# A change to a kernel

A Trainium2 kernel in raw Bass. Each change is traced through the code before it is run; then its result is given, and at the end why.

## The inputs

From the reference program:

~~~python
kernel_name = 'mk_macaron_d1_jaxref_r8_a9ba8a'
_drawn_inputs = setup_inputs
def setup_inputs(seed: int=0):
    np.random.seed(seed)
    _w = jnp.asarray
    def _L0_attn_setup():
        import jax, jax.numpy as jnp
        import numpy as np
        NUM_HEADS = 16
        key = jax.random.key(seed)
        x = jax.random.normal(key, (4, 256, 128), dtype=jnp.float32)
        return {'x': x}
    _L0_attn_in = _L0_attn_setup()
    def _L0_ffn_setup():
        import jax, jax.numpy as jnp
        import numpy as np
        D_MODEL = 128
        NUM_EXPERTS = 8
        TOP_K = 2
        B, S = (4, 256)
        key = jax.random.key(seed)
        ks = jax.random.split(key, 7)
        scale_in = 1.0 / np.sqrt(D_MODEL)
        scale_hid = 1.0 / np.sqrt(2 * D_MODEL)
        return {'x': jax.random.normal(ks[0], (B, S, D_MODEL), dtype=jnp.float32), 'Wg': jax.random.normal(ks[1], (D_MODEL, NUM_EXPERTS), dtype=jnp.float32) * scale_in, 'bg': jnp.zeros((NUM_EXPERTS,), dtype=jnp.float32), 'W1': jax.random.normal(ks[2], (NUM_EXPERTS, D_MODEL, 2 * D_MODEL), dtype=jnp.float32) * scale_in, 'b1': jnp.zeros((NUM_EXPERTS, 2 * D_MODEL), dtype=jnp.float32), 'W2': jax.random.normal(ks[3], (NUM_EXPERTS, 2 * D_MODEL, D_MODEL), dtype=jnp.float32) * scale_hid, 'b2': jnp.zeros((NUM_EXPERTS, D_MODEL), dtype=jnp.float32)}
    _L0_ffn_in = _L0_ffn_setup()
    _d = {'L0_attn_x': _L0_attn_in['x'], 'L0_ffn_Wg': _L0_ffn_in['Wg'], 'L0_ffn_bg': _L0_ffn_in['bg'], 'L0_ffn_W1': _L0_ffn_in['W1'], 'L0_ffn_b1': _L0_ffn_in['b1'], 'L0_ffn_W2': _L0_ffn_in['W2'], 'L0_ffn_b2': _L0_ffn_in['b2']}
    _x0 = _d['L0_attn_x']
    _d['L0_attn_x'] = jax.random.normal(jax.random.fold_in(jax.random.key(seed), 1), (16, 512, 128), dtype=_x0.dtype)
    del _x0
    return _d
def setup_inputs(seed=0):
    import zlib
    import numpy as np
    out = dict(_drawn_inputs(seed))
    spreads = {'L0_ffn_bg': (0.0, 0.1), 'L0_ffn_b1': (0.0, 0.1), 'L0_ffn_b2': (0.0, 0.1)}
    factors = {}
    for name, (base, spread) in spreads.items():
        noise = np.random.default_rng([zlib.crc32(name.encode()), seed]).standard_normal(out[name].shape)
        drawn = base * np.exp(spread * noise) if base else spread * noise
        out[name] = jnp.asarray(drawn.astype(out[name].dtype))
    for name, factor in factors.items():
        out[name] = (out[name] * factor).astype(out[name].dtype)
    return out
~~~

## The kernel

This version passes the check below. Parts that the changes do not touch are left out, as marked.

~~~python
from contextlib import ExitStack
import concourse.bass as bass
import numpy as np
from concourse import mybir
P = 128
S, T, D = 16, 512, 128
J = T // P
E, F = 8, 256
C = F // P
TOPK = 2
AHEAD = 2
SMALL = 4
CHUNKS = 4
PAIR = E // CHUNKS
H, HD = 16, 8
Q = 4
G = H // Q
W = P // Q
UNITS = J * 2
RING = 6
SIDES = 2
EPS = 1e-5
CENTRED = float(T)
# ... lines 24 to 30 stand in the diff
JOBS = WHOLE + S - NJOBS[1]
SORTED = sum(NJOBS)
TILES = 2 * MOST + E - 1
TILE0 = 0, 2 * NJOBS[0] + E - 1, 2 * SORTED + 2 * (E - 1)
# ... lines 35 to 44 stand in the diff
PACE = 2, 4, 7, 8, 10, 12, 13, 16, 17, 20, 22, 24, 26, 27, 30, 32
LAST_SENDS = 2, 4, 6, 8, 10, 12, 14, 16
COLLECTS = [(1, 2, 1, 1, 1, 2, 1, 1)] * 5 + [(2, 2, 1, 1, 2, 2, 1, 1), (2, 2, 2, 2, 2, 0, 0, 0)]
ADDED = {(1, 1): 0, (1, 3): 1, (2, 0): 2, (2, 1): 3, (2, 7): 4, (3, 0): 5, (3, 5): 6, (3, 6): 7, (4, 3): 8, (4, 4): 9,
         (5, 1): 10, (5, 2): 11, (5, 7): 12, (6, 0): 13, (6, 4): 14, (6, 5): 15}
ADDS = 2, 5
LAST_ADDS = 2, 5, 6, 7
F32, F16, I32 = mybir.dt.float32, mybir.dt.float16, mybir.dt.int32
F32R = mybir.dt.float32r
ALU = mybir.AluOpType
ACT = mybir.ActivationFunctionType
AX = mybir.AxisListType
IDENT, TRI = 0, P
MINUS_HALF, EPSILON, MINUS_ONE = TRI + E * E, TRI + E * E + 1, TRI + E * E + 2
BELOW = TRI + E * E + 3
IDENT16 = BELOW + P // 2
BACKWARD = IDENT16 + P // 2
UPTO = BACKWARD + E
START = UPTO + E * E
STEPS = START + E
INDEX = STEPS + MOST
INDEXED = INDEX + TILES
NCONST = INDEXED + TILES
def constants():
    c = np.zeros((P, NCONST), np.float32)
    c[:, IDENT:IDENT + P] = np.eye(P)
# ... lines 71 to 76 left out
    c[:, BACKWARD:BACKWARD + E] = E - np.arange(E)
    c[:, UPTO:UPTO + E * E] = (np.arange(E)[None, :] <= np.arange(E)[:, None]).reshape(-1)
    c[:, START:START + E] = REGION * np.arange(E)
    c[:, STEPS:STEPS + MOST] = T * np.arange(MOST)
    c[:, INDEX:INDEX + TILES] = np.arange(TILES)
    c[:, INDEXED:INDEXED + TILES] = T * np.arange(TILES)
    return c
def reached(eng, sem, value):
    if not isinstance(value, int) or value > 0:
        eng.wait_ge(sem, value)
def seq_of(n):
    return n if n < WHOLE else n - WHOLE + NJOBS[1]
def sorted_seq(q):
    return WHOLE + q if q < GROUP[1] else q - GROUP[1]
def group_of(q):
    return int(q >= GROUP[1])
def tiles_of(t):
    return int(t >= TILE0[1])
def tile_at(t):
    return t - TILE0[tiles_of(t)]
def side(n):
    return (n + WHOLE) % 2
def uses(n):
    return len([k for k in range(n + 1) if side(k) == side(n)])
def before_on_side(n):
    return max([k for k in range(n) if side(k) == side(n)], default=-1)
# ... lines 103 to 113 stand in the diff
    return m % 3 if m < WHOLE * E else (m - WHOLE * E) % 3
def build(nc, x_in, wg_in, bg_in, w1_rows, b1_in, w2_rows, b2_in, const_in, gates_dram, sorted_rows, tile_rows, out):
    with ExitStack() as ctx:
        def sb(name, shape, dt=F32):
            return ctx.enter_context(nc.sbuf_tensor(name, shape, dt))
        def sem(name):
            return ctx.enter_context(nc.semaphore(name))
        def sems(name, n):
            return [sem(f"{name}_{k}") for k in range(n)]
        X = sb("X", [P, S * J * D])
        weights = sb("weights", [P, E, 4, F], F32R)
        WG = sb("WG", [P, W])
        WG_last = sb("WG_last", [P, E])
        b2T = sb("b2T", [P, E])
        K = sb("K", [P, NCONST])
        ones = sb("ones", [P, P])
        ones16 = sb("ones16", [P, P], F16)
        zeros = sb("zeros", [P, D])
        ident = K[:, IDENT:IDENT + P]
        below16 = K[:, BELOW:BELOW + P // 2].bitcast(F16)
        ident16 = K[:, IDENT16:IDENT16 + P // 2].bitcast(F16)
        backward = K[:, BACKWARD:BACKWARD + E].unsqueeze(1).to_broadcast([P, J, E])
        def const(n):
            return K[:, n:n + 1]
        stats, moments, vare, rstd = [{a: sb(a + name, shape) for a in ("f_", "a_", "r_")} for name, shape in (
            ("stats", [P, 2, J, 6]), ("moments", [P, 2, J, 2]), ("vare", [P, 2, J]), ("rstd", [P, 2, J]))]
        less, offset = [{a: sb(a + name, [P, 2, J]) for a in ("f_", "r_")} for name in ("less", "offset")]
        xn = sb("xn", [P, XNS, J, D])
# ... lines 142 to 152 left out
        gate = sb("gate", [P, J, E])
        high, low = sb("high", [P, 3, C, T], F32R), sb("low", [P, 3, C, T], F32R)
        sums = sb("sums", [P, 2, 2, T])
        acc, part = sums[:, 0, :, :], sums[:, 1, :, :]
        rlg = sb("rlg", [P, J, E])
        rtop = sb("rtop", [P, J])
        alike = sb("alike", [P, J, E])
        cand = sb("cand", [P, J, E])
        best = sb("best", [P, J])
        rest = sb("rest", [P, J, E])
        after = sb("after", [P, J])
        diff = sb("diff", [P, J])
        pick = sb("pick", [P, 2, TOPK, J, E])
        taken = sb("taken", [P, 2, 1 + J, E], F16)
        pos = sb("pos", [P, J, E])
        prod = sb("prod", [P, TOPK, J, E])
        slotf = sb("slotf", [P, MOST, TOPK, J])
        slot = sb("slot", [P, XNS, TOPK, J], I32)
        home = sb("home", [P, SORTED, TOPK, J], I32)
        second = sb("second", [P, 2, J])
        den = sb("den", [P, J])
        rinv = sb("rinv", [P, J])
        gates = sb("gates_sorted", [P, SORTED, TOPK, J])
        zrowf = sb("zrowf", [P, E])
        zrow = sb("zrow", [P, 2, E], I32)
# ... lines 178 to 188 stand in the diff
        needed = sb("needed", [P, TILES])
        which = sb("which", [P, TILES])
        whichf = sb("whichf", [P, TILES])
        row = sb("row", [P, 2, TILES], I32)
# ... lines 193 to 198 stand in the diff
        summed = sb("summed", [P, D])
        b2 = summed[0:E, :]
        cent = sb("cent", [P, J, D])
        square = sb("square", [P, J * H, HD])
        pairs = cent[:, :, :].rearrange("p j d -> p (j d)"), square[:, :, :].rearrange("p h i -> p (h i)")
        shift, homef = pairs[1][:, 0:SLOTS], pairs[1][:, SLOTS:2 * SLOTS]
        equal, before, tied, ranks = [pairs[k // 2][:, k % 2 * J * E * E:(k % 2 + 1) * J * E * E].rearrange(
            "p (j e f) -> p j e f", j=J, e=E) for k in range(4)]
        norms = sb("norms", [P, J * H])
        shared = sb("shared", [P, 2, T])
        kq = shared[:, :, :].rearrange("p u t -> p (u t)").bitcast(F16).rearrange("p (u k t) -> p u k t", u=2, k=2)
        gate_rows = shared[0:E, :, :]
        value = sb("value", [P, 2, SIDES, J, G // SIDES, Q, W])
        probs = sb("probs", [P, 4, 2, T])
# ... lines 213 to 222 stand in the diff
        recip = sb("recip", [P, SIDES, J * Q])
        normed = sb("normed", [P, SIDES, J * Q, HD])
        logit_rows = normed[:, :, :, :].rearrange("p r h i -> p (r h i)")[:, 0:P]
        ps = ctx.enter_context(nc.psum_tensor("ps", [P, 8, T], F32))
        PREP, TURN = 6, 7
        MIX, MISC = 6, 7
        TILE_BACK = 6
        def score_pair(n):
            return (n - PAUSE * UNITS) % 3 if n < PAUSE * UNITS else (n - PAUSE * UNITS + 1) % 3
        def score_banks(n):
            return slice(2 * score_pair(n), 2 * score_pair(n) + 2)
        def ring_at(n):
            return n % RING if n < PAUSE * UNITS else (n - PAUSE * UNITS) % RING
        def tile_pair(y, k):
            return (score_pair((S * G if y else PAUSE) * UNITS - 3) + k) % 3
        def tile_turn(t):
            return 2 * tile_pair(tiles_of(t), 0)
        def tile_output(t):
            return 2 * tile_pair(tiles_of(t), 0) + 1
        def tile_bank(t, c):
            return 2 * tile_pair(tiles_of(t), 1 + tile_at(t) % 2) + c
        def hidden_bank(m, c):
            return 2 * (score_pair(m % 2) if m < WHOLE * E else tile_pair(1, 2 - m % 2)) + c
        def output_bank(m):
            return 2 * (score_pair(2) if m < WHOLE * E else tile_pair(1, 0)) + m % 2
        misc16 = ps[:, MISC, :].bitcast(F16)
# ... lines 249 to 255 stand in the diff
 f_gturned f_gate_rows f_gates_stored f_gates_ahead_even f_gates_ahead_odd f_gates_rest_even f_gates_rest_odd
 f_vare a_vare r_vare f_stats f_hidden f_high f_low f_expert f_scaled f_summed f_back f_added
 r_stats r_mean r_rstd c_scaled
 r_xn r_turned r_xnT r_logits r_lg r_ranked r_diff r_taken r_run r_cleared
 r_counted r_pos r_placed r_slot r_exp r_weighed r_gate_one r_gates
 g_base g_zrowf g_zrow g_total g_count g_placed g_row g_home g_expert
 t_turned t_xh t_xl t_weights t_hidden t_high t_low t_expert t_y t_back t_out
 c_half c_added
# ... lines 264 to 270 stand in the diff
        tile_stored = sems("tile_stored", 2)
        gathered = sems("gathered", 2)
# ... lines 273 to 279 stand in the diff
        xs_out = out.rearrange("s (p j) d -> p s (j d)", j=J)
# ... lines 281 to 287 stand in the diff
            return a <= t < b
        def tiles_stored(eng, t):
            eng.wait_ge(tile_stored[0], 16 * ((t + 1) // 2))
            eng.wait_ge(tile_stored[1], 16 * (t // 2))
        @block.sync
        def _(sp):
            def load(s, n):
                sp.dma_start(X[:, s * J * D:(s + n) * J * D].rearrange("p (s c) -> p s c", s=n), xs_in[:, s:s + n]).then_inc(x_loaded(s), 16)
            def clear_tails(y):
                sp.wait_ge(sm["g_zrow"], y + 1)
                for e in range(E):
                    at = nc.sync.value_load(zrow[0:1, y, e:e + 1], min_val=0, max_val=ROWS - 2 * T)
                    sp.dma_start(sorted_rows[y][bass.ds(at, 2 * T), :].rearrange("(p a j) d -> p a (j d)", p=P, j=1),
                                 zeros[:, :].unsqueeze(1).to_broadcast([P, 2 * J, D])).then_inc(tail_cleared[y], 16)
            def load_tile(t):
                y = tiles_of(t)
                if t in TILE0:
                    sp.wait_ge(sm["g_row"], y + 1)
                    sp.wait_ge(tail_cleared[y], 16 * E)
                    for q in range(GROUP[y], GROUP[y + 1]):
                        sp.wait_ge(sent[q % XNS], 16 * TOPK * J * (q // XNS + 1))
                    reached(sp, sm["c_added"], GROUP[y])
                reached(sp, sm["t_turned"], t - 2)
                at = nc.sync.value_load(row[0:1, y, tile_at(t):tile_at(t) + 1], min_val=0, max_val=ROWS - T)
                sp.dma_start(tile_rows_in[:, t % 3, :],
                             sorted_rows[y][bass.ds(at, T), :].rearrange("(p j) d -> p (j d)", j=J)).then_inc(tile_in[t % 3], 16)
            def store_tile(t):
                sp.wait_ge(sm["t_out"], t + 1)
                at = tile_at(t) * T
                sp.dma_start(tile_rows[tiles_of(t)][at:at + T, :].rearrange("(p j) d -> p (j d)", j=J), tile_out[:, t % 2, :]).then_inc(tile_stored[t % 2], 16)
            def store(s):
                sp.dma_start(xs_out[:, bass.ds(s, 1)],
                             tokens(s).rearrange("p (s c) -> p s c", s=1)).then_inc(sm["stored"], 16)
            def store_whole(n):
                sp.wait_ge(sm["f_added"], n + 1)
                store(seq_of(n))
            def store_sorted(q):
                sp.wait_ge(sm["c_added"], q + 1)
                store(sorted_seq(q))
            def store_gates(n):
                sp.wait_ge(sm["f_gate_rows"], n + 1)
                sp.dma_start(gates_dram[side(n)], gate_rows[:, side(n), :]).then_inc(sm["f_gates_stored"], 16)
            def spread_part(n, e):
                u = side(n)
                if e == 0:
                    sp.wait_ge(sm["f_gates_stored"], 16 * (n + 1))
                sp.dma_start(gates_on_all[u][:, e:e + AHEAD, :], gates_dram[u:u + 1, e:e + AHEAD, :].to_broadcast(
                    [P, AHEAD, T])).then_inc(gates_ahead[u] if e == 0 else gates_rest[u], 16)
            def spread_gates(n):
                store_gates(n)
                for e in range(0, E, AHEAD):
                    spread_part(n, e)
            def sync_stream(a, b, at_slot):
                for t in range(a, a + 2):
                    load_tile(t)
                for i in stream(a, b):
                    if in_stream(i + 4, a + 2, b):
                        load_tile(i + 4)
                    if in_stream(i - 2, a, b):
                        store_tile(i - 2)
                    at_slot(i)
            def nothing(i):
                pass
            def second_stream(i):
                if i == TILE0[1] + 11:
                    store_gates(WHOLE)
                    sp.wait_ge(sm["a_turned"], S * G)
                if TILE0[1] + 12 <= i < TILE0[1] + 12 + E // AHEAD:
# ... lines 356 to 362 stand in the diff
                             w2_rows.rearrange("e (c p) d -> p e c d", c=C)[:, at]).then_inc(w2_in[q], 16)
            load(0, 1)
            load_last(0)
            sp.wait_ge(sm["set_up"], 1)
            sp.dma_start(WG[0:P - 1, 0:E], wg_in[0:P - 1, :]).then_inc(sm["small_in"], 16)
            sp.dma_start(WG_last[:, :], wg_in[P - 1:P, :].to_broadcast([P, E])).then_inc(sm["small_in"], 16)
            sp.dma_start(b2[:, :], b2_in).then_inc(sm["small_in"], 16)
            sp.dma_start(WG[P - 1:P, 0:E], bg_in.rearrange("(a e) -> a e", a=1)).then_inc(sm["small_in"], 16)
            load_last(1)
            load_w2(0)
            load_last(2)
            load(1, 1)
            load_last(3)
            load_w2(1)
# ... lines 377 to 382 stand in the diff
                spread_part(0, e)
            for n in range(1, WHOLE):
                if n == 1:
                    sp.wait_ge(sm["w1_low"], CHUNKS)
                    sp.wait_ge(sm["w2_low"], CHUNKS)
# ... lines 388 to 394 stand in the diff
            clear_tails(1)
            sync_stream(TILE0[1], TILE0[2], second_stream)
            for n in range(WHOLE + 1, JOBS):
                sp.wait_ge(sm["f_scaled"], (n - 1) * E)
                spread_gates(n)
                if n >= WHOLE + 2:
                    store_whole(n - 2)
                    store_sorted(GROUP[1] + n - WHOLE - 2)
            store_sorted(SORTED - 4)
            store_sorted(SORTED - 3)
            store_sorted(SORTED - 2)
            store_whole(JOBS - 2)
            store_sorted(SORTED - 1)
            store_whole(JOBS - 1)
            sp.wait_ge(sm["stored"], 16 * S)
        def norm_stats(dve, a, s, n, u):
            for j in range(J):
                nc.vector.bn_stats(stats[a][:, u, j, :], tokens(s, j, 1)).then_inc(sm[a + "stats"], 1)
            for j in range(J):
                dve.wait_ge(sm[a + "stats"], n * J + j + 1)
                ins = nc.vector.bn_aggr(moments[a][:, u, j, :], stats[a][:, u, j, :])
            ins.then_inc(sm[a + "mean"], 1)
        def norm_rows(dve, a, s, n, u, into, free):
            dve.wait_ge(sm[a + "mean"], n + 1)
            dve.wait_ge(sm[a + "rstd"], 2 * n + 1 if a in offset else n + 1)
# ... lines 420 to 434 left out
        def each(column):
            return const(column).to_broadcast([P, J])
# ... lines 437 to 450 left out
        def ffn_turn(pe, n):
            pe.wait_ge(sm["f_xn"], n + 1)
            reached(pe, sm["f_xl"], n)
            if n == 0:
                pe.wait_ge(sm["set_up"], 2)
# ... lines 456 to 469 left out
        def ffn_logits(pe, n):
            pe.wait_ge(sm["f_xnT"], n + 1)
            reached(pe, sm["f_gate_rows"], n)
            if n == 0:
                pe.wait_ge(sm["wg_set"], 1)
# ... lines 475 to 483 left out
        def ffn_turn_gates(pe, n):
            pe.wait_ge(sm["f_gate"], n + 1)
            pe.wait_ge(sm["f_lg"], n + 1)
            if n < WHOLE and early_at(n - 2) is not None:
                pe.wait_ge(sm["r_lg"], early_at(n - 2) + 1)
            if n < WHOLE and early_at(n - 3) is not None:
                pe.wait_ge(sm["r_pos"], early_at(n - 3) + 1)
# ... lines 491 to 495 left out
        def ffn_back(pe, n):
# ... lines 497 to 499 left out
            if early_at(n) is not None:
                pe.wait_ge(sm["r_xnT"], early_at(n) + 1)
# ... lines 502 to 504 left out
        def ffn_hidden(pe, m):
            n, e, u = m // E, m % E, side(m // E)
            if m < E:
                pe.wait_ge(sm["w1_low"], m // PAIR + 1)
# ... lines 509 to 520 left out
                nc.tensor.matmul(o, weights[:, e, 1, at], xh[:, u, :], start=False, stop=True).then_inc(sm["f_hidden"], 1)
        def ffn_expert(pe, m):
            e = m % E
            o = ps[:, output_bank(m), :]
            if m == WHOLE * E + 1:
                pe.wait_ge(sm["t_y"], TILE0[2])
            reached(pe, sm["f_scaled"], m - 1)
            if m < E:
                pe.wait_ge(sm["w2_low"], m // PAIR + 1)
            for c in range(C):
                at = slice(c * P, (c + 1) * P)
                pe.wait_ge(sm["f_high"], m * C + c + 1)
                nc.tensor.matmul(o, weights[:, e, 2, at], high[:, third(m), c, :], start=(c == 0), stop=False)
                nc.tensor.matmul(o, weights[:, e, 3, at], high[:, third(m), c, :], start=False, stop=False)
            for c in range(C):
                at = slice(c * P, (c + 1) * P)
                pe.wait_ge(sm["f_low"], m * C + c + 1)
                ins = nc.tensor.matmul(o, weights[:, e, 2, at], low[:, third(m), c, :], start=False, stop=(c == C - 1))
            ins.then_inc(sm["f_expert"], 1)
        def early_tensor(pe, n, e):
            if e == 7 and early_at(n) is not None:
                pe.wait_ge(sm["f_xl"], n + 3)
                route_turn(pe, early_at(n))
            if e == 0 and early_at(n - 1) is not None:
                pe.wait_ge(sm["f_lg"], n + 2)
                route_logits(pe, early_at(n - 1))
            if e == 1 and early_at(n - 2) is not None:
                pe.wait_ge(sm["f_lg"], min(n + 2, WHOLE))
                if n == WHOLE - 1:
                    pe.wait_ge(sm["a_cent"], 1)
                route_counts(pe, early_at(n - 2))
        def early_vector(dve, n, e):
            if e == 2 and early_at(n) is not None:
                route_stats(dve, early_at(n))
            if early_at(n - 1) is not None:
                if e in (2, 4, 5):
                    route_rank(dve, early_at(n - 1), [(2, 4, 5).index(e)])
            if early_at(n - 2) is not None:
                if e == (4 if n == WHOLE - 1 else 2):
                    route_slots(dve, early_at(n - 2))
                if e == (7 if n == WHOLE - 1 else 4):
                    route_gates(dve, early_at(n - 2))
        def early_scalar(act, n, e):
            if e == 5 and early_at(n) is not None:
                q = early_at(n)
                other = before_in_slot(q)
                if other is not None:
                    act.wait_ge(sent[other % XNS], 16 * TOPK * J * (other // XNS + 1))
                norm_rows_scaled(act, "r_", sorted_seq(q), q, q % 2,
                                 lambda rows, u, j: (xn[:, rows_slot(q), j, 0:D - 1], rows[:, 0:D - 1]), [])
            if e == 7 and early_at(n) is not None:
                q = early_at(n)
                act.wait_ge(sm["r_turned"], q + 1)
                act.wait_ge(sm["f_logits"], n + 3)
                nc.scalar.activation(xnT[:, :], ps[:, PREP, :], ACT.Copy).then_inc(sm["r_xnT"], 1)
            if e == 0 and early_at(n - 1) is not None:
                q = early_at(n - 1)
                act.wait_ge(sm["r_logits"], q + 1)
                reached(act, sm["r_taken"], q)
                nc.scalar.activation(rlg[:, :, :], logits_ps, ACT.Copy).then_inc(sm["r_lg"], 1)
            if e == 1 and early_at(n - 2) is not None:
                route_second(act, early_at(n - 2))
        def early_gpsimd(pool, n, e):
            if e == 3 and early_at(n) is not None:
                norm_pool(pool, "r_", early_at(n), early_at(n) % 2)
            if n < WHOLE - 1 and early_at(n - 2) is not None and e >= 4:
                send(pool, early_at(n - 2), e - 4)
            if n < WHOLE and early_at(n - 3) is not None and e < 4:
                send(pool, early_at(n - 3), e + 4)
        def ffn_tensor(pe, first, last):
            if first == 0:
# ... lines 592 to 595 left out
                pe.wait_ge(sm["small_in"], 16 * SMALL)
                nc.tensor.transpose(ps[:, output_bank(0), 0:E], b2[:, :], ident[0:E, 0:E]).then_inc(sm["b2_turned"], 1)
                ffn_hidden(pe, 1)
            for n in range(first, last):
                for e in range(E):
# ... lines 601 to 607 left out
                    if m == 0:
                        pe.wait_ge(sm["b2_set"], 1)
# ... lines 610 to 618 left out
                        ffn_turn_logits(pe, WHOLE + 1)
                    if e == 2 and n > first:
                        ffn_back(pe, n - 1)
                    if e == (AHEAD + 2 if n in (0, WHOLE) else AHEAD + 1) and n < last - 1:
                        ffn_turn_gates(pe, n + 1)
                    if n < last - 2:
                        if e == 4:
                            ffn_turn(pe, n + 2)
                        if e == 5:
                            ffn_logits(pe, n + 2)
                        if e == 6:
                            ffn_turn_logits(pe, n + 2)
                    early_tensor(pe, n, e)
                    if n == WHOLE - 2 and e == 7:
                        pe.wait_ge(sm["f_gate_rows"], WHOLE)
                        attn_means(pe, 0)
                    if n == WHOLE - 1:
                        if e == 5:
                            pe.wait_ge(sm["a_cent"], 1)
                            pe.wait_ge(sm["r_pos"], EARLY)
                            attn_turn(pe, 0)
                        if e == 6:
                            attn_scores(pe, 0)
                        if e == 7:
                            attn_scores(pe, 1)
# ... lines 644 to 651 stand in the diff
            act.wait_ge(sm["w1_shifted"], q + 1)
            if q == 0:
                act.wait_ge(sm["b1_in"], 16)
            nc.scalar.activation(pair(weights, q)[:, :, 0, :], pair(W1s, q), ACT.Copy).then_inc(sm["w1_high"], 1)
        def second_half_of_w1(dve, q):
            dve.wait_ge(sm["w1_high"], q + 1)
            nc.vector.tensor_tensor(pair(weights, q)[:, :, 1, :], pair(W1s, q), pair(weights, q)[:, :, 0, :].bitcast(F32),
                                    ALU.subtract).then_inc(sm["w1_low"], 1)
        def first_half_of_w2(act, q):
            act.wait_ge(w2_in[q], 16)
            nc.scalar.activation(pair(weights, q)[:, :, 2, :], pair(W2, q), ACT.Copy).then_inc(sm["w2_high"], 1)
        def second_half_of_w2(pool, q):
            pool.wait_ge(sm["w2_high"], q + 1)
            nc.gpsimd.tensor_tensor(pair(weights, q)[:, :, 3, :], pair(W2, q), pair(weights, q)[:, :, 2, :].bitcast(F32),
                                    ALU.subtract).then_inc(sm["w2_low"], 1)
        def shift_wg(dve):
            dve.wait_ge(sm["small_in"], 16 * SMALL)
            nc.vector.tensor_tensor(WG[0:P - 1, 0:E], WG[0:P - 1, 0:E], WG_last[0:P - 1, :], ALU.subtract).then_inc(sm["wg_set"], 1)
        def ffn_low_rows(dve, n):
            dve.wait_ge(sm["f_xh"], n + 1)
            nc.vector.tensor_tensor(xl[:, side(n), :], ps[:, rows_bank(n), :], xh[:, side(n), :].bitcast(F32), ALU.subtract).then_inc(sm["f_xl"], 1)
        def ffn_ranking(dve, n):
            dve.wait_ge(sm["f_lg"], n + 1)
            other = lg[:, :, :].unsqueeze(2).to_broadcast([P, J, E, E])
            own = lg[:, :, :].unsqueeze(3).to_broadcast([P, J, E, E])
# ... lines 677 to 681 left out
            nc.vector.tensor_tensor(below[:, :, :], lg[:, :, :], top[:, :].unsqueeze(2).to_broadcast([P, J, E]),
                                    ALU.subtract).then_inc(sm["f_below"], 1)
        def ffn_gating(dve, n):
# ... lines 685 to 696 left out
            nc.vector.scalar_tensor_tensor(gate[:, :, :], picked[:, :, :], 0.5,
                                           inv[:, :].unsqueeze(2).to_broadcast([P, J, E]), ALU.mult, ALU.mult).then_inc(sm["f_gate"], 1)
        def ffn_stats(dve, n):
            if n < WHOLE:
                dve.wait_ge(x_loaded(seq_of(n)), 16)
# ... lines 702 to 707 left out
        def ffn_norm_rows(dve, n):
            if n in (WHOLE, WHOLE + 1):
                q = max(k for k in range(SORTED) if rows_slot(k) == side(n))
                dve.wait_ge(sent[q % XNS], 16 * TOPK * J * (q // XNS + 1))
# ... lines 712 to 719 left out
        def ffn_vector(dve, first, last):
# ... lines 721 to 731 left out
            def scale(m):
                n, e = m // E, m % E
                u = side(n)
                if e == 0:
                    if n == 0:
                        dve.wait_ge(sm["b2_set"], 1)
# ... lines 738 to 773 left out
            for n in range(first, last):
                for e in range(E):
# ... lines 776 to 810 left out
                    if n == WHOLE - 1:
# ... lines 812 to 821 left out
                        if e == 7:
                            route_stats(dve, EARLY)
# ... lines 824 to 832 left out
        def ffn_copy_rows(act, n):
            act.wait_ge(sm["f_turned"], n + 1)
            reached(act, sm["f_logits"], n)
            if early_at(n - 3) is not None:
                act.wait_ge(sm["r_logits"], early_at(n - 3) + 1)
# ... lines 838 to 869 left out
        def ffn_scalar(act, first, last):
# ... lines 871 to 877 left out
            if first == 0:
# ... lines 879 to 887 left out
                act.wait_ge(sm["b2_turned"], 1)
                nc.scalar.activation(b2T[:, :], ps[:, output_bank(0), 0:E], ACT.Copy).then_inc(sm["b2_set"], 1)
# ... lines 890 to 938 left out
        def ffn_ties(pool, n):
            pool.wait_ge(sm["f_equal"], n + 1)
            tri = K[:, TRI:TRI + E * E].unsqueeze(1).to_broadcast([P, J, E * E])
# ... lines 942 to 990 left out
        def route_stats(dve, q):
            if q < GROUP[1]:
                dve.wait_ge(x_loaded(sorted_seq(q)), 16)
# ... lines 994 to 996 left out
        def route_rows(dve, q):
            other = before_in_slot(q)
            if other is not None:
                dve.wait_ge(sent[other % XNS], 16 * TOPK * J * (other // XNS + 1))
            norm_rows(dve, "r_", sorted_seq(q), q, q % 2, lambda rows, u, j: (xn[:, rows_slot(q), j, 0:D - 1], rows[:, 0:D - 1]),
                      [("f_turned", WHOLE)] if q >= EARLY else [])
        def route_turn(pe, q):
            pe.wait_ge(sm["r_xn"], q + 1)
            for j in range(J):
                ins = nc.tensor.transpose(ps[:, PREP if q < EARLY else MISC, j * P:(j + 1) * P], xn[:, rows_slot(q), j, :], ident)
# ... lines 1007 to 1012 left out
        def route_counts(pe, q):
# ... lines 1014 to 1017 left out
            for j in range(J):
                ins = nc.tensor.matmul(pos_ps[:, j:J, :], ones16[:, :],
                                       taken[:, u, j:j + 1, :].to_broadcast([P, J - j, E]),
# ... lines 1021 to 1089 left out
        def route_copy_logits(dve, q):
            dve.wait_ge(sm["r_logits"], q + 1)
            nc.vector.tensor_copy(rlg[:, :, :], logits_ps).then_inc(sm["r_lg"], 1)
        def route_rank(dve, q, parts=range(3)):
            u = q % 2
            def column(t):
                return t[:, :].unsqueeze(2).to_broadcast([P, J, E])
            if 0 in parts:
                dve.wait_ge(sm["r_lg"], q + 1)
# ... lines 1099 to 1115 left out
            if 2 in parts:
# ... lines 1117 to 1123 left out
                nc.vector.tensor_tensor(taken[:, u, 1:1 + J, :], pick[:, u, 0, :, :], pick[:, u, 1, :, :], ALU.add).then_inc(sm["r_taken"], 1)
                dve.wait_ge(sm["r_taken"], q + 1)
                reached(dve, sm["r_counted"], q)
                with nc.allow_low_precision(reason="whole numbers of at most MOST * J, exact in 16 bits"):
                    nc.vector.tensor_reduce(taken[:, 1 - u, 0, :], taken[:, u, :, :].rearrange("p j e -> p e j"), AX.X, ALU.add).then_inc(sm["r_run"], 1)
        def route_slots(dve, q):
            u = q % 2
            dve.wait_ge(sm["r_counted"], q + 1)
            start = K[:, START:START + E].unsqueeze(1).to_broadcast([P, J, E])
# ... lines 1133 to 1140 left out
            nc.vector.tensor_copy(slot[:, q % XNS, :, :], slotf[:, q - GROUP[group_of(q)], :, :]).then_inc(sm["r_slot"], 1)
# ... lines 1142 to 1161 left out
        def group_tiles(dve, y):
            dve.wait_ge(sm["g_count"], y + 1)
            nc.vector.tensor_tensor(over[:, :, :], count[:, :].unsqueeze(2).to_broadcast([P, E, MOST]),
                                    K[:, STEPS:STEPS + MOST].unsqueeze(1).to_broadcast([P, E, MOST]), ALU.is_gt).then_inc(sm["g_placed"], 1)
            dve.wait_ge(sm["g_placed"], 16 * y + 1)
            nc.vector.tensor_reduce(need[:, :], over[:, :, :], AX.X, ALU.add).then_inc(sm["g_placed"], 1)
            dve.wait_ge(sm["g_placed"], 16 * y + 2)
            nc.vector.tensor_tensor(upto[:, :, :], need[:, :].unsqueeze(1).to_broadcast([P, E, E]),
# ... lines 1170 to 1172 left out
            nc.vector.tensor_reduce(ends[:, :], upto[:, :, :], AX.X, ALU.add).then_inc(sm["g_placed"], 1)
            dve.wait_ge(sm["g_placed"], 16 * y + 5)
            nc.vector.tensor_tensor(past[:, :, :], K[:, INDEX:INDEX + TILES].unsqueeze(2).to_broadcast([P, TILES, E]),
                                    ends[:, :].unsqueeze(1).to_broadcast([P, TILES, E]), ALU.is_ge).then_inc(sm["g_placed"], 1)
            dve.wait_ge(sm["g_placed"], 16 * y + 6)
            dve.wait_ge(sm["g_placed"], 16 * y + 4)
            nc.vector.tensor_tensor(jump[:, :, :], past[:, :, :], skip[:, :].unsqueeze(1).to_broadcast([P, TILES, E]),
                                    ALU.mult).then_inc(sm["g_placed"], 1)
            nc.vector.tensor_reduce(which[:, :], past[:, :, :], AX.X, ALU.add).then_inc(sm["g_placed"], 1)
            dve.wait_ge(sm["g_placed"], 16 * y + 7)
            nc.vector.tensor_reduce(jumped[:, :], jump[:, :, :], AX.X, ALU.add).then_inc(sm["g_placed"], 1)
# ... lines 1184 to 1186 left out
            nc.vector.tensor_tensor(rowf[:, :], jumped[:, :], K[:, INDEXED:INDEXED + TILES], ALU.add).then_inc(sm["g_placed"], 1)
# ... lines 1188 to 1193 left out
        def group_homes(dve, y, step):
            n = NJOBS[y] * TOPK * J
            slots = slotf[:, 0:NJOBS[y], :, :].rearrange("p n k j -> p (n k j)")
            beyond = pairs[0][:, 0:n * (E - 1)].rearrange("p (n e) -> p n e", e=E - 1)
            if step == 0:
                nc.vector.tensor_tensor(beyond, slots.unsqueeze(2).to_broadcast([P, n, E - 1]),
                                        K[:, START + 1:START + E].unsqueeze(1).to_broadcast([P, n, E - 1]), ALU.is_ge).then_inc(sm["g_placed"], 1)
            if step == 1:
                dve.wait_ge(sm["g_placed"], 16 * y + 13)
                nc.vector.tensor_tensor(beyond, beyond, skip[:, 0:E - 1].unsqueeze(1).to_broadcast([P, n, E - 1]),
# ... lines 1204 to 1212 left out
        def combine_half(dve, q, k):
# ... lines 1214 to 1220 left out
            for j in range(J):
                ins = nc.vector.scalar_tensor_tensor(tokens(s, j, 1), found[:, u, k, j, :], gates[:, q, k, j:j + 1], tokens(s, j, 1),
                                                     ALU.mult, ALU.add)
            ins.then_inc(sm["c_half"] if k == 0 else sm["c_added"], 1)
        def scale_half(act, q, k):
# ... lines 1226 to 1230 left out
            for j in range(J):
                ins = nc.scalar.activation(found[:, u, k, j, :], found[:, u, k, j, :], ACT.Copy, scale=gates[:, q, k, j:j + 1])
            ins.then_inc(sm["c_scaled"], 1)
        def add_half(dve, q, k):
# ... lines 1235 to 1238 left out
            nc.vector.tensor_tensor(tokens(s), tokens(s), found[:, q % 2, k, :, :].rearrange("p j d -> p (j d)"),
# ... lines 1240 to 1309 left out
        def send(pool, q, n):
# ... lines 1311 to 1315 left out
            nc.gpsimd.indirect_dma_start(sorted_rows[group_of(q)], bass.IndirectOffsetOnAxis(ap=slot[:, q % XNS, k, j:j + 1], axis=0),
                                         xn[:, rows_slot(q), j, :], None).then_inc(sent[q % XNS], 16)
        def collect(pool, q, n):
# ... lines 1319 to 1325 left out
            nc.gpsimd.indirect_dma_start(found[:, q % 2, k, j, :], None, tile_rows[group_of(q)],
# ... lines 1327 to 1383 left out
        def attn_tensor(pe, a, b):
            for g in range(a, b):
                s, hg = g // G, g % G
                job, earlier = job_at(s), job_at(s - 1)
                for k in range(UNITS):
# ... lines 1389 to 1397 left out
                    if k == (4 if g == 0 else 0) and g + 1 < S * G:
# ... lines 1399 to 1401 left out
                        if hg == 0 and earlier is not None:
                            pe.wait_ge(sm["r_pos"], earlier + 1)
                        if hg == 1 and job is not None:
                            pe.wait_ge(sm["r_xnT"], job + 1)
                        if hg == 2 and job is not None:
                            pe.wait_ge(sm["r_lg"], job + 1)
# ... lines 1408 to 1410 left out
                    if k == 2 and hg == 0 and s in LAST:
                        pe.wait_ge(sm["a_operands"], g + 2)
                        group_base(pe, LAST.index(s))
# ... lines 1414 to 1416 left out
                    if k == 4 and g % SIDES == 0 and g > a:
                        if g + 1 < S * G:
                            pe.wait_ge(sm["a_operands"], g + 2)
                        if hg == 0 and s in LAST:
                            pe.wait_ge(sm["g_zrowf"], LAST.index(s) + 1)
# ... lines 1422 to 1427 left out
                    if k == 6 and hg == 0 and job is not None:
# ... lines 1429 to 1431 left out
                    if k == 6 and hg == 1 and job is not None:
                        pe.wait_ge(sm["a_cent"], s + 2)
                        route_logits(pe, job)
                    if k == 6 and hg == 3 and job is not None:
# ... lines 1436 to 1443 left out
        def attn_centre(dve, s):
# ... lines 1445 to 1447 left out
            nc.vector.scalar_tensor_tensor(cent[:, :, :], xna[:, :, :], CENTRED,
                                           ps[:, MISC, 0:D].unsqueeze(1).to_broadcast([P, J, D]),
# ... lines 1450 to 1452 left out
        def attn_high_rows(dve, s):
            twice = heads.unsqueeze(2).to_broadcast([P, J * H, 2, HD])
# ... lines 1455 to 1481 left out
        def attn_finish(dve, m):
# ... lines 1483 to 1491 left out
            for sd in range(SIDES):
                at = sd * (HD + 1)
                ins = nc.vector.tensor_tensor(normed[:, sd, :, :], back[:, :, at:at + HD],
                                              recip[:, sd, :].unsqueeze(2).to_broadcast([P, J * Q, HD]), ALU.mult)
# ... lines 1496 to 1502 left out
        def attn_vector(dve, a, b):
            for g in range(a, b):
# ... lines 1505 to 1507 left out
                if hg == 0 and earlier is not None:
                    route_slots(dve, earlier)
                if hg == 1 and job is not None:
                    route_copy_rows(dve, job)
                if hg == 2 and job is not None:
# ... lines 1513 to 1520 left out
                if hg == 0 and s in LAST:
                    group_tails(dve, LAST.index(s))
# ... lines 1523 to 1529 left out
                if hg == 0 and job is not None:
# ... lines 1531 to 1545 left out
                if hg == 1 and earlier is not None:
                    route_gates(dve, earlier)
                if hg == 1 and job_at(s + 1) is not None:
                    route_stats(dve, job_at(s + 1))
                if hg == 3 and job is not None:
# ... lines 1551 to 1554 left out
        def attn_scalar(act, a, b):
            for n in range(a * UNITS, b * UNITS):
# ... lines 1557 to 1566 left out
                if n % (G * UNITS) == 2 and job_at(s - 1) is not None:
# ... lines 1568 to 1588 left out
        def attn_gpsimd(pool, s, half):
            earlier = job_at(s - 1)
            if s == 0:
                earlier = early_at(WHOLE - 3)
# ... lines 1593 to 1595 left out
            for i in range(8 * half, 8 * half + 8):
                if s == 0 and i == 0:
                    norm_pool(pool, "r_", EARLY, EARLY % 2)
# ... lines 1599 to 1604 left out
                if i == 14 and job_at(s + 1) is not None:
# ... lines 1606 to 1610 left out
                elif earlier is not None and i % 2 == 0:
# ... lines 1612 to 1616 left out
                if 0 < q < NJOBS[0] and i % 2 == 1 and i < 12:
                    pool.wait_ge(sm["a_probs"], first + PACE[i])
                    collect(pool, q, i // 2 + 2)
                if 0 <= q < NJOBS[0] - 1 and i in (13, 15):
# ... lines 1621 to 1623 left out
        def _(pool):
            nc.gpsimd.memset(WG[:, :], 0.0).then_inc(sm["set_up"], 1)
            nc.gpsimd.memset(xn[:, :, :, D - 1:D], 1.0).then_inc(sm["set_up"], 1)
            nc.gpsimd.memset(ones[:, :], 1.0)
            nc.gpsimd.memset(ones16[:, :], 1.0)
            nc.gpsimd.memset(zeros[:, :], 0.0).then_inc(sm["set_up"], 1)
            nc.gpsimd.memset(value[:, :, :, :, :, :, :], 0.0).then_inc(sm["value_set"], 1)
            pool.wait_ge(sm["value_set"], 1)
            for sd in range(SIDES):
                at = sd * (HD + 1) + HD
                nc.gpsimd.memset(value[:, :, sd, :, :, :, at:at + 1], 1.0).then_inc(sm["value_set"], 1)
            pool.wait_ge(sm["value_set"], 1 + SIDES)
            pool.wait_ge(sm["const_in"], 16)
# ... lines 1637 to 1644 left out
        def _(pe):
# ... lines 1646 to 1671 left out
            pe.wait_ge(sm["const_in"], 16)
# ... lines 1673 to 1680 left out
        def _(act):
# ... lines 1682 to 1696 left out
            act.dma_start(K[:, :], const_in).then_inc(sm["const_in"], 16)
            for q in range(CHUNKS):
                at = slice(q * PAIR, (q + 1) * PAIR)
                act.dma_start(W1[:, at, :], w1_rows.rearrange("e d f -> d e f")[:, at]).then_inc(w1_in[q], 16)
                if q == 0:
                    act.dma_start(W1s[P - 1:P, :, :], b1_in.rearrange("(a e) f -> a e f", a=1)).then_inc(sm["b1_in"], 16)
# ... lines 1703 to 1711 left out
        def _(dve):
# ... lines 1713 to 1742 left out
            dve.wait_ge(sm["const_in"], 16)
# ... lines 1744 to 1767 left out
~~~

## The check

Each version is built for the chip and then run in the instruction-level simulator with its race detector on. The run must end, and the outputs must be finite and agree with the reference within bounds. A version can fail by a data race, a semaphore race, a deadlock, NaN or inf, wrong values, a read of memory that it has not written, or a refusal by the build. The simulator fills memory that was never written with NaN and refuses most reads of bytes that still belong to an earlier tile.

## Change 1, to the kernel above

~~~diff
--- before.py
+++ after.py
@@ -24,7 +24,7 @@
 SCORE = 1.0 / CENTRED ** 2
 UNIT = 4096.0
 SHIFT = 50.0
-NJOBS = 8, 9
+NJOBS = 9, 9
 MOST = max(NJOBS)
 GROUP = 0, NJOBS[0], sum(NJOBS)
 WHOLE = S - NJOBS[0]
@@ -35,10 +35,10 @@
 REGION = MOST * T + T
 ROWS = E * REGION
 SLOTS = MOST * TOPK * J
-XNS = 4
+XNS = 5
 LOW = -3.0e38
-EARLY = 3
-LAST = NJOBS[0] - EARLY - 1, 14
+EARLY = 5
+LAST = NJOBS[0] - EARLY - 1, 13
 RUSH = LAST[0] + 1, LAST[1] + 1
 TILED = WHOLE - 2
 PAUSE = 4 * TILED
@@ -103,11 +103,11 @@
 def job_at(s):
     return s + EARLY if 0 <= s < RUSH[0] else s - TILED + GROUP[1] if TILED <= s < RUSH[1] else None
 def early_base(q):
-    return 1 + 2 * q
+    return q
 def early_at(n):
     return {early_base(q): q for q in range(EARLY)}.get(n)
 def rows_slot(q):
-    return q % XNS if q >= 2 else q + 2
+    return 2 + q % 3 if q < EARLY else (q - EARLY) % XNS
 def before_in_slot(q):
     return max([k for k in range(q) if rows_slot(k) == rows_slot(q)], default=None)
 def third(m):
@@ -178,11 +178,6 @@
         count = sb("count", [P, E])
         need = sb("need", [P, E])
         ends = sb("ends", [P, E])
-        scratch = sb("scratch", [P, 2 * TILES * E + E * MOST])
-        past = scratch[:, 0:TILES * E].rearrange("p (t e) -> p t e", e=E)
-        jump = scratch[:, TILES * E:2 * TILES * E].rearrange("p (t e) -> p t e", e=E)
-        over = scratch[:, 2 * TILES * E:2 * TILES * E + E * MOST].rearrange("p (e n) -> p e n", e=E)
-        upto = scratch[:, TILES * E:TILES * E + E * E].rearrange("p (e f) -> p e f", e=E)
         skip = sb("skip", [P, E])
         jumped = sb("jumped", [P, TILES])
         rowf = sb("rowf", [P, TILES])
@@ -193,6 +188,11 @@
         expert_of = sb("expert_of", [P, 2, TILES], I32)
         chosen = sb("chosen", [P, 3, 4, F], F32R)
         found = sb("found", [P, 2, TOPK, J, D])
+        scratch = found[:, 1, 1, :, :].rearrange("p j d -> p (j d)")
+        past = scratch[:, 0:TILES * E].rearrange("p (t e) -> p t e", e=E)
+        jump = scratch[:, TILES * E:2 * TILES * E].rearrange("p (t e) -> p t e", e=E)
+        over = scratch[:, 2 * TILES * E:2 * TILES * E + E * MOST].rearrange("p (e n) -> p e n", e=E)
+        upto = scratch[:, TILES * E:TILES * E + E * E].rearrange("p (e f) -> p e f", e=E)
         tile_rows_in = found[:, :, :, :, :].rearrange("p u k j d -> p (u k) (j d)")
         tile_y, tile_out = sums[:, 0, :, :], sums[:, 1, :, :]
         xna = sb("xna", [P, J, D])
@@ -213,10 +213,10 @@
         wide = sb("wide", [P, E * T])
         rows16 = wide[:, 0:E * T // 2].bitcast(F16).rearrange("p (k h w) -> p k h w", k=2, w=W)
         ring = [probs[:, k, :, :] for k in range(4)] + [sums[:, k, :, :] for k in range(2)]
-        W1 = wide[:, 0:E * F].rearrange("p (e f) -> p e f", e=E)
-        W1_last = wide[:, E * F:2 * E * F].rearrange("p (e f) -> p e f", e=E)
-        W1s = probs[:, 0:2, :, :].rearrange("p r o t -> p (r o t)").rearrange("p (e f) -> p e f", e=E)
-        W2 = probs[:, 2:4, :, :].rearrange("p r o t -> p (r o t)").rearrange("p (e f) -> p e f", e=E)
+        W1s = wide[:, 0:E * F].rearrange("p (e f) -> p e f", e=E)
+        W2 = wide[:, E * F:2 * E * F].rearrange("p (e f) -> p e f", e=E)
+        W1 = probs[:, 0:2, :, :].rearrange("p r o t -> p (r o t)").rearrange("p (e f) -> p e f", e=E)
+        W1_last = probs[:, 2:4, :, :].rearrange("p r o t -> p (r o t)").rearrange("p (e f) -> p e f", e=E)
         mixed = sb("mixed", [P, T])
         gates_on_all = [wide[:, :].rearrange("p (e t) -> p e t", e=E),
                         probs[:, :, :, :].rearrange("p r o t -> p (r o t)").rearrange("p (e t) -> p e t", e=E)]
@@ -249,7 +249,7 @@
         logits_ps = ps[:, MISC, 0:J * E].rearrange("p (j e) -> p j e", e=E)
         pos_ps = ps[:, MISC, 64:64 + J * E].rearrange("p (j e) -> p j e", e=E)
         count_ps = ps[:, MISC, 128:128 + E]
-        names = """const_in b1_in w1_in_0 w1_in_1 w1_in_2 w1_in_3 w1_last_0 w1_last_1 w1_last_2 w1_last_3 w2_in_0 w2_in_1 w2_in_2 w2_in_3 small_in stored value_set set_up wg_set b2_turned b2_set
+        names = """const_in b1_in w1_in_0 w1_in_1 w1_in_2 w1_in_3 w2_in_0 w2_in_1 w2_in_2 w2_in_3 small_in stored value_set set_up wg_set b2_turned b2_set
  w1_shifted w1_high w1_low w2_high w2_low
  f_mean f_rstd f_xn f_turned f_xnT f_xh f_xl f_logits f_logit_rows f_logits_turned f_lg f_before
  f_equal f_tied f_ranks f_rank f_top f_below f_weight f_picked f_total f_inv f_gate f_again
@@ -264,7 +264,7 @@
  a_stats a_mean a_rstd a_xn a_value a_summed a_means a_cent a_square a_cleared a_high a_low a_norms a_rows
  a_turned a_operands a_scores a_probs a_mixed a_copied a_back a_recip a_normed a_added""".split()
         sm = {n: sem(n) for n in names}
-        x_in_sems = sems("x_loaded", 6)
+        x_in_sems = sems("x_loaded", 7)
         tail_cleared = sems("tail_cleared", 2)
         sent = sems("sent", XNS)
         tile_in = sems("tile_in", 3)
@@ -273,7 +273,6 @@
         gates_ahead = sm["f_gates_ahead_even"], sm["f_gates_ahead_odd"]
         gates_rest = sm["f_gates_rest_even"], sm["f_gates_rest_odd"]
         w1_in = [sm["w1_in_0"], sm["w1_in_1"], sm["w1_in_2"], sm["w1_in_3"]]
-        w1_last = [sm["w1_last_0"], sm["w1_last_1"], sm["w1_last_2"], sm["w1_last_3"]]
         w2_in = [sm["w2_in_0"], sm["w2_in_1"], sm["w2_in_2"], sm["w2_in_3"]]
         block = ctx.enter_context(nc.Block())
         xs_in = x_in.rearrange("s (p j) d -> p s (j d)", j=J)
@@ -281,7 +280,7 @@
         def tokens(s, j=0, n=J):
             return X[:, bass.ds((s * J + j) * D, n * D)]
         def x_loaded(s):
-            return x_in_sems[s if s < 2 else 2 + s // 4]
+            return x_in_sems[{0: 0, 1: 1, 2: 2, 3: 2, 4: 3, 5: 3, 6: 3, 7: 4}.get(s, 3 + s // 4)]
         def stream(a, b):
             return range(a - 2, b + 2)
         def in_stream(t, a, b):
@@ -356,7 +355,7 @@
                     spread_part(WHOLE, (i - TILE0[1] - 12) * AHEAD)
             def load_last(q):
                 at = slice(q * PAIR, (q + 1) * PAIR)
-                sp.dma_start(W1_last[:, at, :], w1_rows.rearrange("e d f -> d e f")[P - 1:P, at].to_broadcast([P, PAIR, F])).then_inc(w1_last[q], 16)
+                sp.dma_start(W1_last[:, at, :], w1_rows.rearrange("e d f -> d e f")[P - 1:P, at].to_broadcast([P, PAIR, F])).then_inc(w1_in[q], 16)
             def load_w2(q):
                 at = slice(q * PAIR, (q + 1) * PAIR)
                 sp.dma_start(W2[:, at, :].rearrange("p e (c d) -> p e c d", c=C),
@@ -377,6 +376,7 @@
             load_w2(2)
             load_w2(3)
             load(2, 2)
+            load(WHOLE, 1)
             store_gates(0)
             for e in range(0, E, AHEAD):
                 sp.wait_ge(sm["w1_shifted"], CHUNKS if e else CHUNKS // 2)
@@ -388,7 +388,7 @@
                 reached(sp, sm["f_scaled"], (n - 1) * E)
                 spread_gates(n)
                 if n < 4:
-                    load((8, 4, 12)[n - 1], 4)
+                    load(*((8, 4), (4, 3), (12, 4))[n - 1])
             sp.wait_ge(sm["set_up"], 3)
             clear_tails(0)
             sync_stream(0, TILE0[1], nothing)
@@ -644,8 +644,7 @@
         def pair(whole, q):
             return whole[:, q * PAIR:(q + 1) * PAIR]
         def shift_w1(dve, q):
-            dve.wait_ge(w1_in[q], 16)
-            dve.wait_ge(w1_last[q], 16)
+            dve.wait_ge(w1_in[q], 2 * 16)
             nc.vector.tensor_tensor(pair(W1s, q)[0:P - 1], pair(W1, q)[0:P - 1], pair(W1_last, q)[0:P - 1],
                                     ALU.subtract).then_inc(sm["w1_shifted"], 1)
         def first_half_of_w1(act, q):
~~~

### Trace

1. The diff in order.
- `NJOBS` 8, 9 becomes 9, 9, which moves `WHOLE`, `GROUP`, `TILE0`, `JOBS`, `SORTED`.
- `XNS` 4 to 5, `EARLY` 3 to 5, `LAST[1]` 14 to 13: slots of `xn` and `slot`, the `sent` semaphores, schedule.
- `early_base`, `rows_slot`: job and slot maps.
- `scratch` moves into `found[:, 1, 1]`.
- `W1s`/`W2` go to `wide`, `W1`/`W1_last` to `probs`.
- `w1_last` semaphores are removed; `load_last` increments `w1_in`; `shift_w1` waits for 32.
- `x_loaded` gets 7 semaphores and a new map; `load(WHOLE, 1)` is added, and the later load becomes `(4, 3)`.

2. Constants. `WHOLE = 7`, `GROUP = 0, 9, 18`, `JOBS = 7 + 16 - 9 = 14`, `SORTED = 18`. `MOST` stays 9, so `TILES = 25`, `NCONST` and `ROWS` stay. `TILE0 = 0, 25, 50`. `LAST = 3, 13`, `RUSH = 4, 14`, `TILED = 5`, `PAUSE = 20`. `job_at` gives 5..8 for s = 0..3 and 9..17 for s = 5..13; with the early 0..4 every q in 0..17 occurs once. Stores: the loop n = 8..13 stores whole 7..11 and sorted 9..13, and the tail stores sorted 14..17 and whole 12, 13. That is 16 stores, meeting `16 * S`. `COLLECTS` sums to 50 + 12 + 10 = 72 = 9 * 8, and 7 rows match jobs 7..13.

3. Loads. Map: 0:0, 1:1, 2 and 3:2, 4..6:3, 7:4, 8..11:5, 12..15:6. Each semaphore gets exactly one DMA: `load(0,1)`, `load(1,1)`, `load(2,2)`, `load(7,1)`, `load(8,4)`, `load(4,3)`, `load(12,4)`. Does an early job read before its load? Early q = 0 is sequence 7, and `route_stats` waits on `x_loaded(7)`, whose load is issued before `store_gates(0)`. q = 1 (sequence 8) at job 1 has `load(8, 4)` at n = 1; q = 5 (sequence 12) at job 6 has n = 3. The wait is `x_loaded(sorted_seq(q)), 16`, so no early read occurs.

4. Weights staging. `side(0) = (0 + 7) % 2 = 1`, so the first gates go to `probs`, which now holds `W1` (columns 0..2047) and `W1_last` (2048..4095). `spread_part(0, 0)` writes columns 0..1023, which is `W1` experts 0..3, chunks 0 and 1; the wait is `CHUNKS // 2 = 2`. Later parts wait for 4. Job 1 has side 0, `wide`, holding `W1s` and `W2`; `sp.wait_ge(sm["w1_low"], CHUNKS)` and `w2_low` cover their last readers. The swap follows the new parity.

5. `w1_in[q]`: the ACT load adds 16 and the SP load adds 16. The only printed wait is `2 * 16`, which can be met only when both have landed in full. The added increment does not let one DMA stand in for the other, because 32 is the total.

6. `scratch` in `found[:, 1, 1]`. Width 2*25*8 + 72 = 472, within 512. `tile_rows_in[:, t % 3]` covers indices 0..2, so it never touches index 3. Collects with odd q and k = 1 do. For y = 0 the sums of `group_tiles` precede `g_row`, which `load_tile` waits for, and tiles precede collects. For y = 1, q = 7 is the last odd q of group 0; sequence 14 has to be finished before attention takes it up around s = 13. DVE reads that half in the combine and writes scratch later. The exact call place is left out, as are the lines that fix q in `attn_gpsimd`. The first group 1 user, q = 9, comes after the second tile stream, which needs `g_row`.

7. Space. `xn` gains 2048 bytes, `scratch` frees 1888, and `home`, `gates` and `slot` gain 32 each: about +256 net. The total cannot be formed from the printed lines.

8. Banks. `score_pair(0) = (0 - 160) % 3 = 2`, formerly 0. `hidden_bank` and `output_bank` take pairs through `score_pair(0..2)`, distinct values 2, 0, 1, and after the split through `tile_pair(1, k)` = 2, 0, 1. All rotate together. `ring_at(159) = 3` and `ring_at(160) = 0`, so slot 0 was last used by 156, not 154. Can ACT overwrite probabilities still being mixed? The tile stream stands between on PE, and the Trainium skill on the tensor engine has matmuls completing in program order, so scores 160 finish after mix 156 if issued after it; the PE call order is left out.

9. Early chain with one job per iteration. `route_logits(n-1)` waits `f_lg >= n+2`, at most 7 = `WHOLE`; `route_turn` waits `f_xl >= n+3`, at most 7. Both counts exist. `pick[:, u]`: at job n, rank handles n-1 and slots/gates handle n-2, opposite parity. `taken`: counts of q-1 are issued at e 1, and the part 2 reduce waits `reached(dve, sm["r_counted"], q)`. `diff` is single: `route_second(n-2)` on ACT at e 1 may read it while DVE ranks n-1 at e 2..5. Later ACT activations feed `f_high`, on which DVE waits directly, so by e 4 the ACT read is behind it; which part writes `diff` is left out. ACT at job 3 e 5 waits for q = 0's sends, whose last is issued by Pool at e 3, with no printed dependence of Pool on that ACT step.

10. Slots: q = 0..4 give 2, 3, 4, 2, 3; q = 5.. give 0, 1, 2, 3, 4, 0... Slots 0 and 1 belong to jobs until `("f_turned", WHOLE)`, which `route_rows` waits on for q >= 5. Predecessors: 3 after 0, 4 after 1, 7 after 3, 8 after 4, 9 after 2, 10 after 5. Jobs 7 and 8 wait for q = 15 and 16, values 512 each, which match sends 0, 5, 10, 15 and 1, 6, 11, 16.

11. Semaphore `sent[2]` serves q = 2 and q = 7, yet q = 2 is waited on by name only at q = 9. Can q = 7's increments meet the 128 meant for q = 2, or `slot[:, 2]` be rewritten under its sends? Before q = 7's rows, `before_in_slot(7) = 3` forces `sent[3] >= 128`. All these sends go out on the Pool queue, q = 2 before q = 3. The Trainium skill's DMA page says that on SWDGE all 16 engines post a strongly ordered increment that lands after every earlier write of that engine, so q = 3's full count implies q = 2's writes and increments. Pairs 0/5, 1/6, 3/8 and 4/9 are ordered by the waits of q = 3, 4, 7 and 8. Whether `route_slots` or `send` holds a further guard is left out.

12. Forecast. The riskiest access is the reuse of `slot[:, 2]` and `sent[2]` by q = 7, closed by the `sent[3]` wait plus the ordered increments, though a stricter view of queues would call it a semaphore race. Next is the `found` alias. Nothing certain fails, so passing is the likelier end.

Verdict before the run: it passes the check (chance of passing: 62 in 100).

### Result

The version failed with a data race.

~~~text
PsumBankConflict: PSUM bank conflict (core 0): Activation READ(ps) and the earlier PE WRITE(ps) both use PSUM bank 7, partitions 0-31, and nothing orders them: the earlier instruction is PE instruction #302 and engine Activation is only synchronized with PE instructions through #285.
Prior Instruction I-3671 :  PE Matmult out=[dt.float32@ps_set+3672:[[4096, 128], [1, 8]]] in=[dt.float16@taken_set+24:[[80, 128], [1, 8]], dt.float16@ones16_set:[[128, 128], [1, 128]]] start_tensor_calc=False stop_tensor_calc=True tile_size=(128, 128) tile_position=(0, 0)  update:S[r_counted]++1
Current Instruction I-11852 : ACT Activation wait:S[r_taken]>=1 out=[dt.float32@rlg_set:[[32, 128], [1, 32]]] in=[dt.float32@ps_set+3584:[[4096, 128], [1, 32]], 0, 1, 0] func=ActivationFunctionType.Copy  update:S[r_lg]++1
~~~

## Trying a fix

Activation reads `ps` from 3584, `logits_ps` in bank 7, for `rlg`; its `S[r_taken]>=1` is `reached(act, sm["r_taken"], q)` with q = 1. The PE write at 3672 = 3584 + 64 + 3 * 8 is `pos_ps` at j = 3, from `taken` of u = 0: `route_counts` of q = 0. `early_base` set it off. With `1 + 2 * q`, logits and counts fell in different jobs; with `q`, at n = 2 PE issues `route_logits` of 1 at e 0 and `route_counts` of 0 at e 1, which waits only for `f_lg`. The waits for `r_lg` and `r_pos` in `ffn_turn_gates` come at e 3, too late. PE has to wait for the copy of q + 1 before counting q, in every early pair; the spacing of one is part of the change and stays.

~~~diff
--- before.py
+++ after.py
@@ -547,4 +547,5 @@
             if e == 1 and early_at(n - 2) is not None:
                 pe.wait_ge(sm["f_lg"], min(n + 2, WHOLE))
+                pe.wait_ge(sm["r_lg"], min(early_at(n - 2) + 2, EARLY))
                 if n == WHOLE - 1:
                     pe.wait_ge(sm["a_cent"], 1)
~~~

The new wait puts ACT's copy of the next job's logits before the counts, and DVE's read of `pos_ps` follows through `r_counted`. The values are 2, 3, 4, 5, 5, all reached by early copies. Those copies need `route_logits` at e 0 and the rank of the job before, both earlier, so a deadlock is unlikely. The main risk is a second fault hidden behind this one, in `diff`, the `found` alias, `sent[2]` or the space. Chance of passing: 66 in 100.

The patched version passed the check.

The pass confirms the cause: the added wait orders the one pair reported, and the same line covers the three later pairs of early jobs. It cures the fault, and the spacing of one job stays. PE gives up counting while ACT still copies the next job's logits. At n = 6 the value 5 adds nothing, since `ffn_turn_gates` awaited it at n = 5. The try's "waits only for `f_lg`" holds for the lines printed in `early_tensor`; lines 1014 to 1017 of `route_counts` are left out and may hold further waits, and it is the message that shows none of them orders this pair. The patched version was not run on a chip.

## Why change 1 failed

The deciding rule is on the Trainium skill's PSUM page: two engines on one bank and quadrant collide even at disjoint columns. Before the change, no iteration had both `early_at(n - 1)` and `early_at(n - 2)`, and the next counts came an iteration later, behind the `ffn_turn_gates` wait. A chip could be harmed where the two overlap in time, since colliding reads mostly return wrong data with status 1004; not run.

The trace in hindsight. Step 9 stopped short. It named both `route_logits(n-1)` and the counts of the job before it ("counts of q-1 are issued at e 1"). It then tested only semaphore counts and the SBUF tensors `pick`, `taken` and `diff`, and never asked which PSUM bank the two stages use. Step 8 on banks checked score, hidden and output pairs and never visited bank 7.

Three printed places would have shown it: the definitions of `logits_ps` and `pos_ps`, the ACT copy that signals `r_lg`, and the call of `ffn_turn_gates`, two slots after the counts, where PE's only printed waits on `r_lg` for early jobs stood.

Step 12's "Nothing certain fails" rested on that gap. The concern in steps 11 and 12 about `sent[2]` and `slot` reuse did not appear in either result; the patched version's one added line leaves it as it was. The arithmetic in steps 2, 7 and 10 recounts correctly. Step 11's "only at q = 9" is false, though its argument does not need it: `load_tile` also waits on `sent[q % XNS]` for every q of the group, q = 2 included, before the first tile.

To carry over. When a change moves the stages of a pipeline closer together, list the PSUM bank and quadrants of every tensor each stage touches. For each two accesses by different engines to one bank and quadrant, reads and writes alike, find a chain of waits that holds the later access until the earlier one is done; its last wait may stand anywhere before the later access on that engine's queue.
